# A change to a kernel

A Trainium2 kernel in Tile for eight cores. Each change is traced through the code before it is run; then its result is given, and at the end why.

## The inputs

From the reference program:

~~~python
kernel_name = 'mk_seq_postln_d1_jaxref_r4_aea2b0'
~~~

The reference program's inputs, by name, type and shape, before any split over the cores:

~~~text
L0_attn_x: bfloat16 [8, 512, 256]
L0_attn_w_down_q: bfloat16 [128, 256]
L0_attn_w_down_kv: bfloat16 [128, 256]
L0_attn_w_up_q: bfloat16 [1024, 128]
L0_attn_w_up_k: bfloat16 [1024, 128]
L0_attn_w_up_v: bfloat16 [1024, 128]
L0_attn_w_out: bfloat16 [256, 1024]
L0_attn_ln_scale: bfloat16 [256]
L0_attn_ln_bias: bfloat16 [256]
L0_ffn_w1_w: bfloat16 [1024, 256]
L0_ffn_w1_s: bfloat16 [1024]
L0_ffn_w2_w: bfloat16 [1024, 256]
L0_ffn_w2_s: bfloat16 [1024]
L0_ffn_h1_w: bfloat16 [1024, 1024]
L0_ffn_h1_s: bfloat16 [1024]
L0_ffn_h2_w: bfloat16 [1024, 1024]
L0_ffn_h2_s: bfloat16 [1024]
L0_ffn_w3_w: bfloat16 [256, 1024]
L0_ffn_w3_s: bfloat16 [256]
~~~

## The kernel

This version passes the check below.

~~~python
import numpy as np
import ml_dtypes
from contextlib import ExitStack
from concourse import mybir
BF = mybir.dt.bfloat16
FP16 = mybir.dt.float16
F32 = mybir.dt.float32
AF = mybir.ActivationFunctionType
OP = mybir.AluOpType
AX = mybir.AxisListType
CORES = ("core_a", "core_b", "hbm")
def input_shard_spec():
    return {
        "L0_attn_x": (CORES, None, None),
    }
def _tables():
    bf = ml_dtypes.bfloat16
    ident = np.eye(128, dtype=np.float32)
    sel = np.zeros((128, 128), np.float32)
    sel[0, :] = 1.0
    sel[64, :] = 1.0
    inv = 1.0 / 10000.0 ** (np.arange(0, 64, 2, dtype=np.float32) / 64)
    ang = np.outer(np.arange(512, dtype=np.float32), inv)
    full_c = np.concatenate([np.cos(ang), np.cos(ang)], -1)[:, ::2]
    full_s = np.concatenate([np.sin(ang), np.sin(ang)], -1)[:, ::2]
    freq = (np.arange(128) % 64) // 2
    cos = full_c.T[freq]
    sin = full_s.T[freq] * np.where(np.arange(128) % 2 == 0, -1.0, 1.0)[:, None]
    a = np.concatenate([ident, 2.0 * ident, sel], 1).astype(bf)
    b = np.concatenate([cos, sin], 1).astype(np.float16)
    return a, b
def kernel(tc, ins, outs):
    nc = tc.nc
    out = outs[0]
    x = ins["L0_attn_x"]
    EPS = 1e-5
    tabA, tabB = _tables()
    tA = nc.inline_tensor(tabA, name="tabA")
    tB = nc.inline_tensor(tabB, name="tabB")
    ET = mybir.EngineType
    with ExitStack() as es:
        cst = es.enter_context(tc.sbuf_pool(name="cst", bufs=1))
        wk = es.enter_context(tc.sbuf_pool(name="wk", bufs=2))
        psx = es.enter_context(tc.psum_pool(name="psx", bufs=1))
        psum_stack = ExitStack()
        pse = psum_stack.enter_context(tc.psum_pool(name="pse", bufs=3))
        psv = psum_stack.enter_context(tc.psum_pool(name="psv", bufs=1))
        def etile(dt=F32):
            return pse.tile([128, 2, 512 if dt == F32 else 1024], dt, tag="e", name="e")
        def vtile(n=512, dt=F32):
            return psv.tile([128, n], dt, tag="v", name="v")
        def xtile(n=512, dt=F32):
            return psx.tile([128, n], dt, tag="x", name="x")
        consts = cst.tile([128, 384], BF, name="consts")
        ident, ident2, sel = [consts[:, i * 128:(i + 1) * 128] for i in range(3)]
        ident16 = cst.tile([128, 128], FP16, name="ident16")[:]
        x_sb = cst.tile([128, 4, 256], BF, name="x_sb")
        tab = cst.tile([128, 1024], FP16, name="tab")
        cosT, sinT = tab[:, 0:512], tab[:, 512:1024]
        wd = cst.tile([128, 2, 256], BF, name="wd")
        rowsL = cst.tile([4, 128], BF, name="rowsL")
        rows = cst.tile([32, 128], BF, name="rows")
        wT = {nm: cst.tile([128, 1024], BF, name="wT_" + nm) for nm in "qkv"}
        wTs = cst.tile([128, 2, 256], BF, name="wTs")
        wgO = cst.tile([128, 8, 256], BF, name="wgO")
        wgA = cst.tile([128, 2, 2, 1024], BF, name="wgA")
        wgB = cst.tile([128, 8, 8, 128], BF, name="wgB")
        wgC = cst.tile([128, 8, 8, 128], BF, name="wgC")
        wg3 = cst.tile([128, 8, 256], BF, name="wg3")
        s3 = cst.tile([128, 256], BF, name="s3")
        def row(ap):
            return ap.rearrange("(a b) -> a b", b=128)
        es.enter_context(tc.manual_schedule())
        x_r = x[0].rearrange("(c p) f -> p c f", p=128)
        nc.sync.dma_start(out=x_sb[:, 0:2], in_=x_r[:, 0:2])
        nc.sync.dma_start(out=x_sb[:, 2:4], in_=x_r[:, 2:4])
        nc.scalar.dma_start(out=wd[:, 0, :], in_=ins["L0_attn_w_down_q"][:, :])
        nc.sync.dma_start(out=consts[:], in_=tA[:, :])
        nc.scalar.dma_start(out=wd[:, 1, :], in_=ins["L0_attn_w_down_kv"][:, :])
        nc.gpsimd.dma_start(out=rowsL[0:2, :], in_=row(ins["L0_attn_ln_scale"][:]))
        nc.scalar.dma_start(out=tab[:], in_=tB[:, :])
        nc.gpsimd.dma_start(out=rowsL[2:4, :], in_=row(ins["L0_attn_ln_bias"][:]))
        for nm in "qkv":
            nc.sync.dma_start_transpose(out=wT[nm][:], in_=ins["L0_attn_w_up_" + nm][:, :])
        for i, nm in enumerate(["w1_s", "w2_s", "h1_s", "h2_s"]):
            nc.sync.dma_start(out=rows[8 * i:8 * i + 8, :], in_=row(ins["L0_ffn_" + nm][:]))
        nc.sync.dma_start(out=s3[:], in_=ins["L0_ffn_w3_s"][:].rearrange("(o f) -> o f", o=1).broadcast_to([128, 256]))
        def load_wide(dst, nm):
            for i in range(2):
                yield lambda i=i: nc.sync.dma_start_transpose(
                    out=dst[:, 4 * i:4 * i + 4, :], in_=ins[nm][:, i * 512:(i + 1) * 512])
        def load_rows(dst, nm):
            for i in range(2):
                yield lambda i=i: nc.sync.dma_start_transpose(
                    out=dst[:, :, i * 512:(i + 1) * 512], in_=ins[nm][i * 512:(i + 1) * 512, :])
        def load_blocks(dst, nm):
            for o in range(8):
                yield lambda o=o: nc.sync.dma_start_transpose(
                    out=dst[:, o], in_=ins[nm][o * 128:(o + 1) * 128, :])
        loads = [*load_wide(wgO, "L0_attn_w_out"), *load_rows(wgA[:, 0], "L0_ffn_w1_w"),
                 *load_rows(wgA[:, 1], "L0_ffn_w2_w"), *load_wide(wg3, "L0_ffn_w3_w"),
                 *load_blocks(wgB, "L0_ffn_h1_w"), *load_blocks(wgC, "L0_ffn_h2_w")]
        def load(n):
            for f in loads[:n]:
                f()
            del loads[:n]
        every = [cst.tile([128, 8, n * 256], BF, name=f"every{i}") for i, n in enumerate((2, 1, 1))]
        def gather(dst, src, sem):
            inc = cc.remote_dma_broadcast_einops(dst, src, remote_sem=sem, repeat="R p f -> S p R f")
            cc.wait_inc(sem, inc, acquire=[dst])
        warm = cst.tile([128, 512], BF, name="warm")
        nc.vector.memset(warm[:], 0.0)
        epst = cst.tile([128, 1], F32, name="epst")
        nc.vector.memset(epst[:], EPS)
        scr = cst.tile([128, 1], F32, name="scr")
        nc.scalar.activation(scr[:], epst[:], AF.Sqrt)
        mhalf = cst.tile([128, 4], F32, name="mhalf")
        nc.gpsimd.memset(mhalf[:], -0.5)
        one4 = cst.tile([128, 4], F32, name="one4")
        nc.gpsimd.memset(one4[:], 1.0)
        nc.gpsimd.tensor_tensor(one4[:], one4[:], mhalf[:], op=OP.pow)
        mts = [cst.tile([128, 512], BF, name=f"mt{i}") for i in range(2)]
        for m in mts:
            nc.gpsimd.memset(m[:], 0.0)
        mxp = cst.tile([128, 4, 128], BF, name="mxp")
        nc.vector.memset(mxp[:], 0.0)
        v_sb = cst.tile([128, 4, 16, 65], BF, name="v_sb")
        nc.gpsimd.memset(v_sb[:, :, :, 64:65], 1.0)
        def rstd_of(mv, n, tag):
            t = wk.tile([128, n], F32, tag="ve" + tag, name="ve")
            nc.gpsimd.tensor_scalar(t[:], mv, EPS, None, op0=OP.add)
            r = wk.tile([128, n], F32, tag="rs" + tag, name="rs")
            nc.gpsimd.tensor_tensor(r[:], t[:], mhalf[:, 0:n], op=OP.pow)
            return r
        def rstd_act(mv, n, tag):
            sd = cst.tile([128, n], F32, name="sd" + tag)
            nc.scalar.activation(sd[:], mv, AF.Sqrt, bias=epst[:], scale=1.0)
            return sd
        def rstd_inv(sd, n, tag):
            r = cst.tile([128, n], F32, name="ri" + tag)
            nc.vector.reciprocal(r[:], sd[:])
            return r
        st = cst.tile([128, 4, 6], F32, name="st")
        mv = cst.tile([128, 4, 2], F32, name="mv")
        rs = []
        def x_stats(c):
            nc.vector.bn_stats(st[:, c, :], x_sb[:, c, :])
        def x_aggr(c):
            nc.vector.bn_aggr(mv[:, c, :], st[:, c, :])
        x_stats(0)
        x_stats(1)
        x_aggr(0)
        x_stats(2)
        x_aggr(1)
        rs.append(rstd_act(mv[:, 0:2, 1], 2, "a0"))
        x_stats(3)
        x_aggr(2)
        rs[0] = rstd_inv(rs[0], 2, "a0")
        x_aggr(3)
        rs.append(rstd_act(mv[:, 2:4, 1], 2, "a1"))
        nc.gpsimd.tensor_copy(ident16, ident)
        wps = etile()
        def warm_pe(n):
            for _ in range(n):
                nc.tensor.matmul(wps[:, 0, :], warm[:, 0:128], warm[:], start=True, stop=True)
        warm_pe(8)
        wdT = cst.tile([128, 2, 2, 128], BF, name="wdT")
        scl = cst.tile([128, 4], F32, name="scl")
        pt = vtile(1024, BF)
        for a in range(2):
            for b in range(2):
                o = (a * 2 + b) * 128
                nc.tensor.transpose(pt[:, o:o + 128], wd[:, a, b * 128:(b + 1) * 128], ident)
        nc.tensor.transpose(pt[:, 512:516], rowsL[:], ident[0:4, 0:4])
        nc.scalar.copy(wdT[:].rearrange("p a b f -> p (a b f)"), pt[:, 0:512])
        nc.scalar.copy(scl[:], pt[:, 512:516])
        warm_pe(1)
        xh = cst.tile([128, 4, 256], FP16, name="xh")
        for c in range(4):
            if c == 1:
                rs[1] = rstd_inv(rs[1], 2, "a1")
            nc.vector.tensor_scalar(
                xh[:, c, :], x_sb[:, c, :], mv[:, c, 0:1], rs[c // 2][:, c % 2:c % 2 + 1],
                op0=OP.subtract, op1=OP.mult)
        def up_swap(i):
            src = wT["qk"[i]][:, 0:256].rearrange("p (j e) -> p j e", e=2)
            dst = wTs[:, i, :].rearrange("p (j e) -> p j e", e=2)
            for e in range(2):
                nc.gpsimd.tensor_copy(dst[:, :, 1 - e], src[:, :, e])
        ph = {(0, 0): xtile(256, FP16)[:], (0, 1): etile(FP16)[:, 0, 0:256],
              (1, 0): etile(FP16)[:, 0, 0:256], (1, 1): vtile(256, FP16)[:]}
        hT = [[cst.tile([128, 256], FP16, name=f"hT{t}{d}") for d in range(2)] for t in range(2)]
        cT = [cst.tile([128, 512], FP16, name=f"cT{a}") for a in range(2)]
        for t in range(2):
            for c in range(2):
                for d in range(2):
                    nc.tensor.transpose(ph[t, d][:, c * 128:(c + 1) * 128],
                                        xh[:, 2 * t + c, d * 128:(d + 1) * 128], ident16)
        up_swap(0)
        up_swap(1)
        for t, d in ((0, 0), (0, 1), (1, 1), (1, 0)):
            if t == d:
                nc.scalar.activation(hT[t][d][:], ph[t, d], AF.Identity, scale=scl[:, d:d + 1], bias=scl[:, 2 + d:3 + d])
            else:
                nc.vector.tensor_scalar(hT[t][d][:], ph[t, d], scl[:, d:d + 1], scl[:, 2 + d:3 + d],
                                        op0=OP.mult, op1=OP.add)
        nc.scalar.activation(scr[:], epst[:], AF.Exp)
        pq, pk = [etile()[:, 0, 0:256] for _ in range(2)], vtile()
        halves = [slice(0, 256), slice(256, 512)]
        for a in range(2):
            for t, hf in enumerate(halves):
                for d in range(2):
                    nc.tensor.matmul((pq[t], pk[:, hf])[a], wdT[:, a, d, :], hT[t][d][:], start=d == 0, stop=d == 1)
        for t, hf in enumerate(halves):
            nc.vector.tensor_scalar(cT[0][:, hf], pq[t], 0.125, None, op0=OP.mult)
        nc.vector.tensor_copy(cT[1][:], pk[:])
        qkr = [cst.tile([128, 2, 512], FP16, name=f"r{p}") for p in range(8)]
        cb = cosT.unsqueeze(1).broadcast_to([128, 2, 512])
        sb = sinT.unsqueeze(1).broadcast_to([128, 2, 512])
        AB = {}
        def proj(p, i, ps, swapped=False):
            nm = ("q", "k")[i]
            w = wTs[:, i, p * 128:(p + 1) * 128] if swapped else wT[nm][:, p * 128:(p + 1) * 128]
            nc.tensor.matmul(ps, w, cT[i][:], start=True, stop=True)
        def ab_tiles(p):
            AB[p] = [wk.tile([128, 2, 512], FP16, tag=t, name=t) for t in ("A", "B", "t1", "t2")]
        def stage_P(p, i, ps):
            if i == 0:
                ab_tiles(p)
            A, B = AB[p][0:2]
            proj(p, i, ps)
            nc.scalar.copy(A[:, i, :], ps)
            if i == 1:
                for e in range(2):
                    nc.sync.dma_start(out=B[e:128:2], in_=A[1 - e:128:2])
        def rope_t1(p):
            (nc.vector if p in (1, 2, 3, 5) else nc.gpsimd).tensor_tensor(AB[p][2][:], AB[p][0][:], cb, op=OP.mult)
        def rope_r(p):
            A, B, t1, t2 = AB[p]
            nc.gpsimd.tensor_tensor(t2[:], B[:], sb, op=OP.mult)
            nc.gpsimd.tensor_tensor(qkr[p][:], t1[:], t2[:], op=OP.add)
        load(3)
        ab_tiles(0)
        A, B, t1, t2 = AB[0]
        pAq, pBq, pAk, pBk = etile(), etile(), etile(), vtile()
        proj(0, 0, pAq[:, 0, :])
        proj(0, 0, pBq[:, 0, :], True)
        proj(0, 1, pAk[:, 0, :])
        proj(0, 1, pBk[:], True)
        nc.scalar.copy(A[:, 1, :], pAk[:, 0, :])
        nc.scalar.copy(B[:, 1, :], pBk[:])
        nc.vector.tensor_tensor(t1[:, 0, :], pAq[:, 0, :], cosT, op=OP.mult)
        nc.vector.tensor_tensor(t2[:, 0, :], pBq[:, 0, :], sinT, op=OP.mult)
        nc.vector.tensor_tensor(qkr[0][:, 0, :], t1[:, 0, :], t2[:, 0, :], op=OP.add)
        nc.vector.tensor_tensor(t1[:, 1, :], A[:, 1, :], cosT, op=OP.mult)
        nc.vector.tensor_tensor(t2[:, 1, :], B[:, 1, :], sinT, op=OP.mult)
        nc.vector.tensor_tensor(qkr[0][:, 1, :], t1[:, 1, :], t2[:, 1, :], op=OP.add)
        ab_tiles(1)
        pA, pB = etile(), etile()
        for i in range(2):
            proj(1, i, pA[:, i, :])
        for i in range(2):
            proj(1, i, pB[:, i, :], True)
        nc.scalar.copy(AB[1][0][:].rearrange("p a b -> p (a b)"), pA[:].rearrange("p a b -> p (a b)"))
        nc.scalar.copy(AB[1][1][:].rearrange("p a b -> p (a b)"), pB[:].rearrange("p a b -> p (a b)"))
        DIRECT = (0,)
        LATE = (7,)
        mxs = {}
        def stage_M(p, c):
            r = qkr[p]
            s = etile()
            for h in range(2):
                qs = slice(c * 128, (c + 1) * 128) if p in LATE else slice(c, 512, 4)
                nc.tensor.matmul(s[:, h, :], r[h * 64:(h + 1) * 64, 0, qs],
                                 r[h * 64:(h + 1) * 64, 1, :], start=True, stop=True)
            if p in LATE:
                dst = mxp[:, c, 0:128:64]
            else:
                if c == 0:
                    mxs[p] = wk.tile([128, 2, 4], BF, tag="mx", name="mx")
                dst = mxs[p][:, :, c]
            nc.vector.tensor_reduce(dst, s[:], axis=AX.X, op=OP.max, negate=True)
        def late_MT(p, ps, copy):
            for c in range(4):
                nc.tensor.matmul(ps[:, c * 128:(c + 1) * 128], mxp[:, c, :], ident, start=True, stop=True)
            copy(mts[p % 2][:], ps)
        def stage_MT(p):
            if p in DIRECT or p in LATE:
                return
            for h in range(2):
                nc.sync.dma_start(out=mts[p % 2][64 * h:64 * h + 1, :].rearrange("o (p c) -> o p c", c=4),
                                  in_=mxs[p][:, h, :])
        pTs = {}
        def stage_X(p, c):
            r = qkr[p]
            s = etile()
            for h in range(2):
                nc.tensor.matmul(s[:, h, :], r[h * 64:(h + 1) * 64, 0, c * 128:(c + 1) * 128],
                                 r[h * 64:(h + 1) * 64, 1, :], start=True, stop=True)
            mx = wk.tile([128, 2], F32, tag="mxd", bufs=3, name="mxd")
            nc.vector.tensor_reduce(mx[:], s[:], axis=AX.X, op=OP.max, negate=True)
            if c == 0:
                pTs[p] = wk.tile([128, 2, 4, 512], BF, tag="pT", bufs=3, name="pT")[:]
            def ex():
                pr = wk.tile([128, 2, 512], BF, tag="pr", bufs=4, name="pr")
                for h in range(2):
                    nc.scalar.activation(pr[:, h, :], s[:, h, :], AF.Exp, bias=mx[:, h:h + 1])
                nc.sync.dma_start_transpose(
                    out=pTs[p].rearrange("p h k q -> p (h k) q")[:, :, c * 128:(c + 1) * 128],
                    in_=pr[:].rearrange("p h k -> p (h k)"))
                if c == 3:
                    pTs[p] = pTs[p].rearrange("p h k q -> p k h q")
            return ex
        def stage_E(p, c, defer=False):
            r = qkr[p]
            if c == 0:
                pTs[p] = wk.tile([128, 4, 2, 512], BF, tag="pT", bufs=3, name="pT")[:]
            pT = pTs[p]
            ss = etile()
            for h in range(2):
                nc.tensor.matmul(ss[:, h, :], r[h * 64:(h + 1) * 64, 1, c * 128:(c + 1) * 128],
                                 r[h * 64:(h + 1) * 64, 0, :], start=True, stop=False)
            for h in range(2):
                nc.tensor.matmul(ss[:, h, :], sel[h * 64:(h + 1) * 64, :],
                                 mts[p % 2][h * 64:(h + 1) * 64, :], start=False, stop=True)
            def ex():
                nc.scalar.activation(pT[:, c], ss[:], AF.Exp)
            if defer:
                return ex
            ex()
        at = cst.tile([128, 8, 4, 128], BF, name="at")
        atT = cst.tile([128, 8, 512], BF, name="atT")
        avs = {}
        def stage_V(p, i):
            h, half = i // 2, i % 2
            hh = 2 * p + h
            if half == 0:
                avs[hh] = (xtile if h and p < 6 else vtile)()
            av = avs[hh][:, 0:260].rearrange("p (c f) -> p c f", c=4)
            for c in (2 * half, 2 * half + 1):
                for k in range(4):
                    nc.tensor.matmul(av[:, c, :], pTs[p][:, k, h, c * 128:(c + 1) * 128],
                                     v_sb[:, k, hh, :], start=k == 0, stop=k == 3)
        def stage_N(p, h):
            av = avs[2 * p + h][:, 0:260].rearrange("p (c f) -> p c f", c=4)
            rc = wk.tile([128, 4, 1], F32, tag="rc", bufs=3, name="rc")
            nc.vector.reciprocal(rc[:], av[:, :, 64:65])
            return lambda: nc.vector.tensor_tensor(at[:, p, :, h * 64:(h + 1) * 64], av[:, :, 0:64],
                                                   rc[:].broadcast_to([128, 4, 64]), op=OP.mult)
        def stage_AT(p):
            nc.sync.dma_start_transpose(out=atT[:, p, :].rearrange("p (c t) -> p c t", c=4),
                                        in_=at[:, p].rearrange("p c f -> p (c f)"))
        sclF = cst.tile([128, 32], F32, name="sclF")
        def share_rows():
            p = ftile(64, BF, tag="s")
            nc.tensor.transpose(p[:, 0:32], rows[:], ident[0:32, 0:32])
            nc.scalar.copy(sclF[:], p[:, 0:32])
        def v_proj(c):
            for hf in range(2):
                p = (xtile if hf else vtile)()
                nc.tensor.matmul(p[:], cT[1][:, c * 128:(c + 1) * 128], wT["v"][:, hf * 512:(hf + 1) * 512],
                                 start=True, stop=True)
                nc.scalar.copy(v_sb[:, c, hf * 8:(hf + 1) * 8, 0:64], p[:].rearrange("p (h f) -> p h f", h=8))
        stage_P(2, 0, xtile()[:])
        stage_P(2, 1, vtile()[:])
        rope_t1(1)
        rope_r(1)
        x0 = [stage_X(0, c) for c in range(3)]
        x0[0]()
        stage_P(3, 0, xtile()[:])
        stage_P(3, 1, vtile()[:])
        x0.append(stage_X(0, 3))
        for f in x0[1:]:
            f()
        rope_t1(2)
        rope_r(2)
        v_proj(0)
        stage_M(1, 0)
        stage_M(1, 1)
        stage_M(1, 2)
        v_proj(1)
        stage_M(1, 3)
        stage_MT(1)
        rope_t1(3)
        rope_r(3)
        stage_M(2, 0)
        stage_P(4, 0, vtile()[:])
        stage_P(4, 1, xtile()[:])
        rope_t1(4)
        rope_r(4)
        stage_M(2, 1)
        v_proj(2)
        v_proj(3)
        stage_M(2, 2)
        def P(p, i, tile):
            return lambda: stage_P(p, i, tile()[:])
        def rope(p):
            rope_t1(p)
            rope_r(p)
        def AT(p):
            return lambda: stage_AT(p)
        misc = {
            (1, 0): P(5, 0, xtile), (1, 1): P(5, 1, xtile), (1, 3): P(6, 0, vtile),
            (2, 1): P(6, 1, xtile), (2, 3): P(7, 0, vtile), (3, 1): P(7, 1, xtile),
        }
        t1s = {(1, 2): 5, (2, 2): 6, (3, 2): 7}
        yo, rs2 = {}, {}
        def out_proj(c, js):
            if 0 in js:
                if c < 2:
                    yo[c] = (xtile(256) if c == 0 else ftile(tag="f"))[:]
                    nc.tensor.matmul(yo[c], ident2, x_sb[:, c, :], start=True, stop=False)
                elif c == 2:
                    both = psy.tile([128, 512], F32, name="yo23")[:]
                    nc.tensor.matmul(both, ident2, x_sb[:, 2:4, :].rearrange("p c f -> p (c f)"),
                                     start=True, stop=False)
                    yo[2], yo[3] = both[:, 0:256], both[:, 256:512]
            for j in js:
                nc.tensor.matmul(yo[c], atT[:, j, c * 128:(c + 1) * 128], wgO[:, j, :],
                                 start=False, stop=j == 7 and c != 2)
        seq = [(p, c) for p in range(8) for c in range(4)]
        norm = []
        for p in range(1, 6):
            for i in range(4):
                s = 4 * p + i
                stage_E(p, i)
                if s + 7 < len(seq):
                    stage_M(*seq[s + 7])
                while norm:
                    norm.pop()()
                if i == 0 and p < 7:
                    stage_MT(p + 1)
                if i == 0 and p > 1:
                    stage_AT(p - 2)
                if i in (2, 3):
                    load(1)
                if (p, i) in t1s:
                    rope(t1s[(p, i)])
                stage_V(p - 1, i)
                if i % 2 == 1:
                    norm.append(stage_N(p - 1, i // 2))
                f = misc.get((p, i))
                if f:
                    f()
        def E(s):
            stage_E(*seq[s])
        def M(s):
            stage_M(*seq[s])
        def V(p, i):
            stage_V(p, i)
            if i % 2 == 1:
                norm.append(stage_N(p, i // 2))
        def flush():
            while norm:
                norm.pop()()
        E(24)
        M(31)
        flush()
        stage_AT(4)
        V(5, 0)
        E(25)
        V(5, 1)
        flush()
        late_MT(7, etile()[:, 0, :], nc.vector.tensor_copy)
        E(26)
        V(5, 2)
        E(27)
        V(5, 3)
        E(28)
        flush()
        stage_AT(5)
        E(29)
        V(6, 0)
        V(6, 1)
        flush()
        E(30)
        E(31)
        V(6, 2)
        V(6, 3)
        flush()
        load(32)
        nc.gpsimd.tensor_tensor(wg3[:], wg3[:], s3[:].unsqueeze(1).broadcast_to([128, 8, 256]), op=OP.mult)
        out_proj(0, range(5))
        psum_stack.close()
        psf = es.enter_context(tc.psum_pool(name="psf", bufs=3))
        psy = es.enter_context(tc.psum_pool(name="psy", bufs=1))
        pss = es.enter_context(tc.psum_pool(name="pss", bufs=3))
        turn = [0]
        def ftile(n=256, dt=F32, tag=None):
            if tag is None:
                tag = "fsfsfsx"[turn[0] % 7]
                turn[0] += 1
            if tag == "x":
                return xtile(n, dt)
            return (psf if tag == "f" else pss).tile([128, n], dt, tag=tag, name=tag)
        cc = es.enter_context(tc.collective(
            replica_groups=[list(range(8))],
            shared_outs=[e[:] for e in every], sems=6))
        x1 = cst.tile([128, 4, 256], BF, name="x1")
        x1T = cst.tile([128, 2, 512], BF, name="x1T")
        mv2 = cst.tile([128, 4, 2], F32, name="mv2")
        rc7 = cst.tile([128, 4, 2, 1], F32, name="rc7")
        pVs = {}
        def tail_N(c):
            pVh = pVs[c][:].rearrange("p (h f) -> p h f", h=2)
            nc.vector.reciprocal(rc7[:, c], pVh[:, :, 64:65])
            nc.vector.tensor_tensor(at[:, 7, c, :].rearrange("p (h f) -> p h f", h=2),
                                    pVh[:, :, 0:64], rc7[:, c].broadcast_to([128, 2, 64]), op=OP.mult)
        def tail_V(c, defer=False):
            pV = pVs[c] = ftile(130, tag="s")
            for h in range(2):
                for k in range(4):
                    nc.tensor.matmul(pV[:, h * 65:(h + 1) * 65], pTs[7][:, k, h, c * 128:(c + 1) * 128],
                                     v_sb[:, k, 14 + h, :], start=k == 0, stop=k == 3)
            if not defer:
                tail_N(c)
        def tail_T(c, eng):
            pa = ftile(128, BF, tag="s")
            nc.tensor.transpose(pa[:], at[:, 7, c, :], ident)
            eng(atT[:, 7, c * 128:(c + 1) * 128], pa[:])
        def ln_stats(c):
            s = wk.tile([128, 6], F32, tag="st2", name="st2")
            nc.vector.bn_stats(s[:], yo[c])
            nc.vector.bn_aggr(mv2[:, c, :], s[:])
        def ln_apply(c):
            nc.vector.tensor_scalar(x1[:, c, :], yo[c], mv2[:, c, 0:1], rs2[c // 2][:, c % 2:c % 2 + 1],
                                    op0=OP.subtract, op1=OP.mult)
        def x1_T(c, eng):
            px = ftile(256, BF, tag="s")
            for d in range(2):
                nc.tensor.transpose(px[:, d * 128:(d + 1) * 128], x1[:, c, d * 128:(d + 1) * 128], ident)
            eng(x1T[:, :, c * 128:(c + 1) * 128], px[:].rearrange("p (d f) -> p d f", d=2))
        tail_V(0)
        pa = ftile(512, BF, tag="s")
        for c in range(4):
            nc.tensor.transpose(pa[:, c * 128:(c + 1) * 128], at[:, 6, c, :], ident)
        nc.scalar.copy(atT[:, 6, :], pa[:])
        tail_V(1)
        out_proj(1, range(2))
        tail_T(0, nc.vector.tensor_copy)
        out_proj(1, range(2, 4))
        tail_T(1, nc.vector.tensor_copy)
        out_proj(0, [5, 6, 7])
        nc.scalar.activation(scr[:], epst[:], AF.Sqrt)
        share_rows()
        ln_stats(0)
        out_proj(1, range(4, 8))
        ln_stats(1)
        sd2 = rstd_act(mv2[:, 0:2, 1], 2, "b")
        nc.scalar.activation(scr[:], epst[:], AF.Silu)
        tail_V(2)
        rs2[0] = rstd_inv(sd2, 2, "b")
        ln_apply(0)
        ln_apply(1)
        tail_V(3, defer=True)
        out_proj(2, range(7))
        out_proj(3, range(2))
        x1_T(0, nc.vector.tensor_copy)
        tail_N(3)
        out_proj(3, range(2, 4))
        x1_T(1, nc.vector.tensor_copy)
        tail_T(2, nc.vector.tensor_copy)
        out_proj(3, range(4, 7))
        s1v, s2v, h1v, h2v = [sclF[:, 8 * i:8 * i + 8] for i in range(4)]
        G = wk.tile([128, 8, 512], BF, tag="pT", bufs=3, name="G")
        H1 = wk.tile([128, 8, 512], BF, tag="pT", bufs=3, name="H1")
        H2 = G
        mv3 = cst.tile([128, 4, 2], F32, name="mv3")
        y = cst.tile([128, 4, 256], BF, name="y")
        def hs(t):
            return slice(t * 256, t * 256 + 256)
        def ffn_G(t, o):
            pp = [ftile(), ftile()]
            for j in range(2):
                for d in range(2):
                    nc.tensor.matmul(pp[j][:], wgA[:, j, d, o * 128:(o + 1) * 128],
                                     x1T[:, d, hs(t)], start=d == 0, stop=d == 1)
            sa = wk.tile([128, 256], BF, tag="sa", name="sa")
            nc.scalar.activation(sa[:], pp[0][:], AF.Silu, scale=s1v[:, o:o + 1])
            nc.vector.scalar_tensor_tensor(G[:, o, hs(t)], pp[1][:], s2v[:, o:o + 1], sa[:],
                                           op0=OP.mult, op1=OP.mult)
        def ffn_H(a, b, src, dst, wg, sv):
            n = b - a
            def mm(pp, o, ks):
                for k in ks:
                    nc.tensor.matmul(pp[:, 0:n], wg[:, o, k, :], src[:, k, a:b],
                                     start=k == 0, stop=k == 7)
            def ev(pp, o):
                nc.scalar.activation(dst[:, o, a:b], pp[:, 0:n], AF.Gelu, scale=sv[:, o:o + 1])
            pps = [ftile() for _ in range(4)]
            for o in range(4):
                mm(pps[o], o, range(7))
            for o in range(4):
                mm(pps[o], o, [7])
                ev(pps[o], o)
            for o in range(4, 8):
                pp = ftile()
                mm(pp, o, range(8))
                ev(pp, o)
        yps, rs3 = {}, {}
        def ffn_w3(c):
            yp = ftile()[:]
            if c == 3:
                nc.tensor.matmul(yp, ident, x1[:, c, :], start=True, stop=False)
            for k in range(8):
                nc.tensor.matmul(yp, H2[:, k, c * 128:(c + 1) * 128], wg3[:, k, :],
                                 start=c < 3 and k == 0, stop=k == 7)
            yps[c] = yp
        def fin_res(c):
            z = wk.tile([128, 256], F32, tag="z", bufs=3, name="z")
            nc.vector.tensor_tensor(z[:], yps[c], x1[:, c, :], op=OP.add)
            yps[c] = z[:]
        def fin_stats(c, act=False):
            s = wk.tile([128, 6], F32, tag="st2", name="st2")
            nc.vector.bn_stats(s[:], yps[c])
            nc.vector.bn_aggr(mv3[:, c, :], s[:])
            if act:
                rs3[c] = rstd_inv(rstd_act(mv3[:, c, 1:2], 1, "t"), 1, "t")
            else:
                rs3[c] = rstd_of(mv3[:, c, 1:2], 1, "c")
        def fin_y(c):
            nc.vector.tensor_scalar(y[:, c, :], yps[c], mv3[:, c, 0:1], rs3[c][:], op0=OP.subtract, op1=OP.mult)
        def fin_out(i, c0, n):
            gather(every[i][:], y[:, c0:c0 + n, :].rearrange("p c f -> p (c f)"), cc.sems[i])
            for c in range(n):
                nc.sync.dma_start(out=out[:, (c0 + c) * 128:(c0 + c + 1) * 128, :].rearrange("r p f -> p r f"),
                                  in_=every[i][:, :, c * 256:(c + 1) * 256])
        ffn_G(0, 0)
        tail_T(3, nc.vector.tensor_copy)
        ffn_G(0, 1)
        out_proj(2, [7])
        ffn_G(0, 2)
        out_proj(3, [7])
        for o in range(3, 8):
            ffn_G(0, o)
        ln_stats(2)
        ln_stats(3)
        rs2[1] = rstd_of(mv2[:, 2:4, 1], 2, "b")
        ln_apply(2)
        ln_apply(3)
        ffn_H(0, 256, G, H1, wgB, h1v)
        x1_T(2, nc.vector.tensor_copy)
        x1_T(3, nc.vector.tensor_copy)
        ffn_H(0, 256, H1, H2, wgC, h2v)
        ffn_G(1, 0)
        ffn_G(1, 1)
        ffn_G(1, 2)
        ffn_w3(0)
        for o in range(3, 8):
            ffn_G(1, o)
            if o == 5:
                fin_res(0)
        fin_stats(0)
        ffn_w3(1)
        fin_res(1)
        fin_stats(1)
        fin_y(0)
        fin_y(1)
        fin_out(0, 0, 2)
        ffn_H(256, 384, G, H1, wgB, h1v)
        ffn_H(256, 384, H1, H2, wgC, h2v)
        ffn_w3(2)
        fin_res(2)
        fin_stats(2)
        fin_y(2)
        fin_out(1, 2, 1)
        ffn_H(384, 512, G, H1, wgB, h1v)
        ffn_H(384, 512, H1, H2, wgC, h2v)
        nc.scalar.activation(scr[:], epst[:], AF.Sqrt)
        ffn_w3(3)
        fin_stats(3, act=True)
        fin_y(3)
        last = [slice(i * 32, (i + 1) * 32) for i in range(4)]
        incs = [cc.remote_dma_broadcast_einops(every[2][q], y[q, 3, :], remote_sem=cc.sems[2 + i],
                                               repeat="R p f -> S p R f") for i, q in enumerate(last)]
        for i, q in enumerate(last):
            cc.wait_inc(cc.sems[2 + i], incs[i], acquire=[every[2][q]])
            (nc.sync, nc.scalar, nc.sync, nc.sync)[i].dma_start(
                out=out[:, 384 + q.start:384 + q.stop, :].rearrange("r p f -> p r f"), in_=every[2][q])
~~~

## The check

Each version is built for the chip and then run in the instruction-level simulator with its race detector on. The run must end, and the outputs must be finite and agree with the reference within bounds. A version can fail by a data race, a semaphore race, a deadlock, NaN or inf, wrong values, a read of memory that it has not written, or a refusal by the build. The simulator fills memory that was never written with NaN and refuses most reads of bytes that still belong to an earlier tile. Tile gives a tile its slot at its first write; tiles of one tag take their slots in the order in which the code first writes them, while other ready work may be reordered; a deadlock over slots is found when the kernel is built. The race detector takes semaphore waits and drains, with what follows from them, as order. Queue order serves between TensorE's matmuls and transposes, except in the row-tile case below; on another engine it does not order a compute instruction's write after an earlier compute instruction's read, whatever the distance. It also counts as data races, when nothing orders them, two engines on one PSUM bank and 32-partition quadrant, reads included; two matmuls from different row tiles of one tiling mode into one bank and quadrant; and two Pool instructions in which different Q7 cores both read or both write the same 16 partitions, the cores being counted from each operand's start partition. A wait on an engine's compute instruction covers its earlier compute instructions. Most reads of SBUF or PSUM bytes last written under another tensor's name are refused, padding included.

## Change 1, to the kernel above

~~~diff
--- before.py
+++ after.py
@@ -345,8 +345,12 @@
             av = avs[2 * p + h][:, 0:260].rearrange("p (c f) -> p c f", c=4)
             rc = wk.tile([128, 4, 1], F32, tag="rc", bufs=3, name="rc")
             nc.vector.reciprocal(rc[:], av[:, :, 64:65])
-            return lambda: nc.vector.tensor_tensor(at[:, p, :, h * 64:(h + 1) * 64], av[:, :, 0:64],
-                                                   rc[:].broadcast_to([128, 4, 64]), op=OP.mult)
+            dst = at[:, p, :, h * 64:(h + 1) * 64]
+            if h and p in (2, 3):
+                def on_act(c):
+                    nc.scalar.activation(dst[:, c, :], av[:, c, 0:64], AF.Identity, scale=rc[:, c, :])
+                return [lambda: (on_act(0), on_act(1)), lambda: (on_act(2), on_act(3))]
+            return [lambda: nc.vector.tensor_tensor(dst, av[:, :, 0:64], rc[:].broadcast_to([128, 4, 64]), op=OP.mult)]
         def stage_AT(p):
             nc.sync.dma_start_transpose(out=atT[:, p, :].rearrange("p (c t) -> p c t", c=4),
                                         in_=at[:, p].rearrange("p c f -> p (c f)"))
@@ -426,8 +430,8 @@
                 stage_E(p, i)
                 if s + 7 < len(seq):
                     stage_M(*seq[s + 7])
-                while norm:
-                    norm.pop()()
+                if norm:
+                    norm.pop(0)()
                 if i == 0 and p < 7:
                     stage_MT(p + 1)
                 if i == 0 and p > 1:
@@ -438,7 +442,7 @@
                     rope(t1s[(p, i)])
                 stage_V(p - 1, i)
                 if i % 2 == 1:
-                    norm.append(stage_N(p - 1, i // 2))
+                    norm.extend(stage_N(p - 1, i // 2))
                 f = misc.get((p, i))
                 if f:
                     f()
@@ -449,10 +453,10 @@
         def V(p, i):
             stage_V(p, i)
             if i % 2 == 1:
-                norm.append(stage_N(p, i // 2))
+                norm.extend(stage_N(p, i // 2))
         def flush():
             while norm:
-                norm.pop()()
+                norm.pop(0)()
         E(24)
         M(31)
         flush()
~~~

### Trace

1. The hunks in order.
- Hunk 1, `stage_N`: the return value becomes a list. For h = 1 and p in (2, 3) it holds two closures, each issuing two `nc.scalar.activation(... AF.Identity, scale=rc[:, c, :])` from PSUM `av` into `at[:, p, c, 64:128]`. Otherwise it holds one closure with the old VectorE multiply. Tags touched: `rc` (3 slots), and the `x`/`v` PSUM tiles.
- Hunk 2, main loop: `while norm: norm.pop()()` becomes `if norm: norm.pop(0)()`, at most one closure per trip.
- Hunk 3, main loop: `append` becomes `extend`.
- Hunk 4, `V` and `flush`: `extend`, and `pop(0)` in a loop that still empties the list.

2. Operands of the new ScalarE instruction. `av[:, c, 0:64]` is [128, 64] fp32 in PSUM, `dst[:, c, :]` is [128, 64] bf16 in SBUF, and `rc[:, c, :]` is [128, 1] fp32 in SBUF. The Trainium skill's page on ScalarE gives `func(scale * in + bias)` with scale as a per-partition pointer operand, and lets that engine read PSUM. The output is in SBUF, so the 4-byte rule for PSUM writes does not apply. The arithmetic is the old product, av times 1/sum. `AF.Identity` already serves the `hT` activations. The operands are legal.

3. Closures. `dst`, `av`, `rc` and `on_act` are locals of one `stage_N` call, so each list keeps its own values. `lambda: (on_act(0), on_act(1))` covers c = 0, 1 and the second lambda c = 2, 3, so all four chunks are covered once both have run. Late binding of a loop variable is not involved.

4. When does the list drain? Run the loop from p = 1, where `stage_N(p - 1, i // 2)` is called at i = 1 and i = 3.
- (1,1): extend with N(0,0), one closure. (1,2): pop it. (1,3): extend with N(0,1), one closure.
- (2,0): pop it, list empty. (2,1): N(1,0). (2,2): pop. (2,3): N(1,1), one closure since p = 1 is outside (2, 3).
- (3,0): pop, list empty; then `stage_AT(1)`. Both halves of `at[:, 1]` have been issued.
- (3,1): N(2,0), one closure. (3,2): pop. (3,3): N(2,1) with h = 1 and p = 2, so two closures, called a (c = 0, 1) and b (c = 2, 3).

Up to here at most one closure is waiting at any pop, so popping one is the same as popping all.

5. Trip (4,0) is the first with two closures waiting. The body in order: `stage_E(4, 0)`; `stage_M(*seq[23])`; `norm.pop(0)()` runs a only; `stage_MT(5)`; then `if i == 0 and p > 1: stage_AT(p - 2)`, that is `stage_AT(2)`. Is b issued before it? The list still holds b, and no other line drains it before `stage_AT(2)`. Closure b runs at trip (4,1), by the `if norm` of that trip.

6. What does `stage_AT(2)` read? `in_=at[:, p].rearrange("p c f -> p (c f)")` with p = 2 reads all 512 columns, c = 0..3 and f = 0..127. The writers of `at[:, 2]` issued so far are N(2,0), columns f = 0..63 for all four c, and a, columns f = 64..127 for c = 0 and 1. Columns f = 64..127 of c = 2 and 3 have no writer. That is 2 x 64 bf16, 256 bytes in each of the 128 partitions.

7. Could those bytes have been written earlier under the name `at`? `at` is `cst.tile([128, 8, 4, 128], BF, name="at")` in a pool with bufs=1. No memset of it is printed; `v_sb`, `mxp`, `mts` and `warm` get memsets, `at` does not. The other writes of `at` are `stage_N` for other p, and `tail_N`, which writes `at[:, 7]`. Slice p = 2 is disjoint from all of them, so nothing covers the gap.

8. Can the order be rescued? The code runs under `manual_schedule`, and Tile derives dependencies from traced order. A DMA traced before b's write has no read-after-write edge from b; it gets the opposite edge, so b's ScalarE writes must wait for the transposing DMA to finish reading. The DMA therefore reads the unwritten bytes on every schedule. No data race arises, because the later write is ordered behind the read.

9. Is the result used? `stage_AT(2)` writes `atT[:, 2, :]`, read by `out_proj` for j = 2. Only p = 6 and p = 7 get another transpose into `atT`, through the tail, so `atT[:, 2]` is never rebuilt. Tokens of chunks 2 and 3 for head 5 would carry the fill value into `yo[2]` and `yo[3]`, and from there into the output.

10. The same for p = 3. N(3,1) gives two closures at (4,3). (5,0) pops the first, then `stage_AT(3)` reads `at[:, 3]` whole, and the second runs at (5,1). This is a second instance of the same fault.

11. The remaining places. PSUM reuse: `avs[5]` is an x tile; b reads it at (4,1), and the next x tile with a write is `avs[7]` in `stage_V(3, 2)` at (4,2), traced later and so ordered behind b. For p = 3, the second closure at (5,1) precedes `stage_V(4, 2)` at (5,2). `misc` has no x tile at p = 4 or 5. The `rc` tag: N(2,1) takes a slot at (3,3), N(3,0) at (4,1) after b, so three slots suffice.

12. The hand-off to the tail: after p = 5 the list holds N(4,1), one closure, and `flush()` after `M(31)` drains it before `stage_AT(4)`. `stage_AT(5)` likewise follows `flush()`. These reads are covered.

13. Weighing. The build has nothing to refuse and no slot cycle shows. The first fault, certain on every schedule, is `stage_AT(2)` at trip (4,0) reading `at[:, 2, 2:4, 64:128]` before closure b writes it. The simulator's NaN fill makes a NaN report the nearest rival, but the cause met first is the read of never-written SBUF by the transposing DMA. The forecast is a failure as a read of unwritten memory.

Verdict before the run: it reads memory that it has not written, or goes out of bounds (chance of passing: 3 in 100).

### Result

The version read memory that it had not written, or went out of bounds.

~~~text
concourse.bass_interp.WorkerFailure: Worker process crashed during simulation: 1 (exit code 1), 2 (exit code 1), 3 (exit code 1), 4 (exit code 1), 5 (exit code 1), 6 (exit code 1), 7 (exit code 1), 8 (exit code 1)
Worker 1 raised RuntimeError: Attempt to read data for sbuf tensor at_294 (id: 66) accessed memory that's partially uninitialized
(The other workers' errors are in this exception's `raised`, and on stderr.)
~~~

## Trying a fix

Steps 5 to 7 found this fault, and step 10 its second instance: `at_294` is the tile `at`, partially uninitialized when `stage_AT` reads it whole with one closure still queued. The transpose must follow the second pop, which keeps both closures spread over two trips.

~~~diff
--- before.py
+++ after.py
@@ -435,5 +435,5 @@
                 if i == 0 and p < 7:
                     stage_MT(p + 1)
-                if i == 0 and p > 1:
+                if i == 1 and p > 1:
                     stage_AT(p - 2)
                 if i in (2, 3):
~~~

At trips (4,1) and (5,1) the second closure is popped before `stage_AT(2)` and `stage_AT(3)`, so all of each slice has a traced writer. For p = 2 and 3 the list is already empty by then. `atT` is read only after the loop. The x tile is released before `stage_V` at i = 2, and `rc` keeps its three slots. The remaining risk is something in the ScalarE reads that the early stop hid; it looks small. Chance of passing: 93 in 100.

The patched version passed the check.

The run confirms that `stage_AT` one trip later cures the fault and keeps the split multiply and the one-closure pops; the patched version was not run on a chip. The try's "reads it whole" is false of the tile `at`: `in_=at[:, p]` reads one slice. What it gives up is the earlier issue of the transposes for p = 0 to 3; `stage_AT(0)` and `stage_AT(1)` move too, though their lists were empty in time.

## Why change 1 failed

The rule, from the check's text: a version can fail by a read of memory that it has not written; a transposing DMA's read of SBUF bytes that no instruction has written is refused. It decides the case at (4,0), where `stage_AT(2)` is issued ahead of a write it needs.

In the passing kernel `while norm:` emptied the list before `stage_AT` in the same trip, and each entry was one whole multiply.

A chip would be harmed (not run): `atT[:, 2]` would take leftover SBUF contents for head 5, chunks 2 and 3.

The trace in hindsight. Steps 5 and 6 decided it, and they hold. The result bears out step 7's answer that those bytes had no earlier writer. The second instance in step 10, `stage_AT(3)` at (5,0), is removed by the same moved line; no run shows that instance on its own. Step 11's view that the later PSUM reads stay safe agrees with the pass of the patched version in the simulator. No step rested on left-out lines.

To carry over. When one deferred write is split into several queue entries and the loop drains one entry per trip, check at each reader that no entry still waiting writes bytes it reads. Here that reader was the transposing DMA in the same trip.
